# PSUM bank assignment of the expert hidden-layer matmuls in the first FFN, and the waits that guard bank reuse

A Trainium2 kernel in raw Bass, reviewed for correctness before it was run.

## The reference

~~~python
import numpy as np
import jax
import jax.numpy as jnp
def _softmax(x, axis=-1):
    return jax.nn.softmax(x, axis=axis)
def _gelu(x):
    return jax.nn.gelu(x, approximate=True)
def _silu(x):
    return jax.nn.silu(x)
def _sigmoid(x):
    return jax.nn.sigmoid(x)
def _layernorm(x, axis=-1, eps=1e-05):
    m = jnp.mean(x, axis=axis, keepdims=True)
    v = jnp.var(x, axis=axis, keepdims=True)
    return (x - m) / jnp.sqrt(v + eps)
def _scatter_add(tgt, idx, src, axis=0):
    return tgt.at[idx].add(src)
def _segment_sum(src, seg, n):
    return jax.ops.segment_sum(src, seg, n)
kernel_name = 'mk_xattn_ffn_d2_seqx_r8_d925c9'
def setup_inputs(seed: int=0):
    np.random.seed(seed)
    _w = jnp.asarray
    def _rec_inputs():
        import jax
        import jax.numpy as jnp
        _rk = jax.random.key(seed)
        x = -0.0001033 + 0.9999 * jax.random.normal(jax.random.fold_in(_rk, 1), (4, 512, 128), jnp.float32)
        _lenS = 512 - jax.random.randint(jax.random.fold_in(_rk, 7), (4,), 0, max(1, 512 // 4) + 1, jnp.int32)
        _lenS2 = 77 - jax.random.randint(jax.random.fold_in(_rk, 8), (4,), 0, max(1, 77 // 4) + 1, jnp.int32)
        _ctx_1024P = jax.random.normal(jax.random.fold_in(_rk, 11), (4, 16, 128), jnp.float32)
        _ctx_1024c = jax.random.dirichlet(jax.random.fold_in(_rk, 511), 0.3 * jnp.ones((16,), jnp.float32), (4, 77))
        _ctx_1024t = jnp.einsum('bsk,bkd->bsd', _ctx_1024c, _ctx_1024P)
        _ctx_1024t = _ctx_1024t * jax.lax.rsqrt(jnp.mean(jnp.square(_ctx_1024t)) + 1e-12) * 0.953939
        ctx_1024 = -0.000292821 + 1.00034 * (_ctx_1024t + 0.3 * jax.random.normal(jax.random.fold_in(_rk, 611), (4, 77, 128), jnp.float32))
        return (x, ctx_1024)
    x, ctx_1024 = _rec_inputs()
    def _L0_xattn_setup():
        import jax, jax.numpy as jnp
        import numpy as np
        from jax import lax
        B, T, F = (32, 128, 128)
        CONV_UNITS = 256
        SHORT_UNITS = 256
        RATE = 4
        key = jax.random.key(seed)
        k1, k2, k3 = jax.random.split(key, 3)
        inputs = jax.random.normal(k1, (B, T, F), dtype=jnp.float32)
        memory = jax.random.normal(k2, (B, CONV_UNITS + SHORT_UNITS, F), dtype=jnp.float32)
        conv_w = jax.random.normal(k3, (RATE, F, F), dtype=jnp.float32) * 0.02
        conv_b = jnp.zeros((F,), dtype=jnp.float32)
        return {'inputs': inputs, 'memory': memory, 'conv_w': conv_w, 'conv_b': conv_b, 'conv_units': CONV_UNITS, 'short_units': SHORT_UNITS, 'rate': RATE}
    _L0_xattn_all = _L0_xattn_setup()
    _L0_xattn_in = {k: v for k, v in _L0_xattn_all.items() if k in ('conv_w', 'conv_b')}
    del _L0_xattn_all
    def _L0_ffn_setup():
        import jax, jax.numpy as jnp
        import numpy as np
        E = 8
        K = 2
        key = jax.random.key(seed)
        ks = jax.random.split(key, 8)
        B, T, d = (4, 256, 128)
        h = 4 * d // E
        s = 0.02
        X = jax.random.normal(ks[0], (B, T, d), jnp.float32)
        routing_W = jax.random.normal(ks[1], (E, d), jnp.float32) * s
        expert_bias = jnp.zeros((E,), jnp.float32)
        sW1 = jax.random.normal(ks[2], (d, h), jnp.float32) * s
        sb1 = jnp.zeros((h,), jnp.float32)
        sW2 = jax.random.normal(ks[3], (h, d), jnp.float32) * s
        sb2 = jnp.zeros((d,), jnp.float32)
        rW1 = jax.random.normal(ks[4], (E, d, h), jnp.float32) * s
        rb1 = jnp.zeros((E, h), jnp.float32)
        rW2 = jax.random.normal(ks[5], (E, h, d), jnp.float32) * s
        rb2 = jnp.zeros((E, d), jnp.float32)
        return dict(X=X, routing_W=routing_W, expert_bias=expert_bias, sW1=sW1, sb1=sb1, sW2=sW2, sb2=sb2, rW1=rW1, rb1=rb1, rW2=rW2, rb2=rb2)
    _L0_ffn_all = _L0_ffn_setup()
    _L0_ffn_in = {k: v for k, v in _L0_ffn_all.items() if k in ('routing_W', 'expert_bias', 'sW1', 'sb1', 'sW2', 'sb2', 'rW1', 'rb1', 'rW2', 'rb2')}
    del _L0_ffn_all
    def _L1_xattn_setup():
        import jax, jax.numpy as jnp
        import numpy as np
        EMBED = 128
        HEADS = 16
        HEAD_DIM = EMBED // HEADS
        key = jax.random.key(seed)
        ks = jax.random.split(key, 11)
        B, S = (2, 256)
        scale = 1.0 / np.sqrt(EMBED)
        inp = {'Q': jax.random.normal(ks[0], (B, S, EMBED), jnp.float32), 'K': jax.random.normal(ks[1], (B, S, EMBED), jnp.float32), 'V': jax.random.normal(ks[2], (B, S, EMBED), jnp.float32), 'Wq': jax.random.normal(ks[3], (EMBED, EMBED), jnp.float32) * scale, 'bq': jnp.zeros((EMBED,), jnp.float32), 'Wk': jax.random.normal(ks[4], (EMBED, EMBED), jnp.float32) * scale, 'bk': jnp.zeros((EMBED,), jnp.float32), 'Wv': jax.random.normal(ks[5], (EMBED, EMBED), jnp.float32) * scale, 'bv': jnp.zeros((EMBED,), jnp.float32), 'Wo': jax.random.normal(ks[6], (EMBED, EMBED), jnp.float32) * scale, 'bo': jnp.zeros((EMBED,), jnp.float32)}
        return inp
    _L1_xattn_all = _L1_xattn_setup()
    _L1_xattn_in = {k: v for k, v in _L1_xattn_all.items() if k in ('Wq', 'bq', 'Wk', 'bk', 'Wv', 'bv', 'Wo', 'bo')}
    del _L1_xattn_all
    def _L1_ffn_setup():
        import jax, jax.numpy as jnp
        import numpy as np
        D_MODEL = 128
        EXPANSION = 4
        D_HIDDEN = D_MODEL * EXPANSION
        NUM_STAGES = int(np.log2(D_HIDDEN))
        def butterfly(y, weights, dim):
            lead = y.shape[:-1]
            for stage in range(weights.shape[0]):
                s = 2 ** stage
                nb = dim // (2 * s)
                yr = y.reshape(*lead, nb, 2, s)
                a = yr[..., 0, :]
                b = yr[..., 1, :]
                w = weights[stage].reshape(nb, s, 2, 2)
                na = w[..., 0, 0] * a + w[..., 0, 1] * b
                nb2 = w[..., 1, 0] * a + w[..., 1, 1] * b
                y = jnp.stack([na, nb2], axis=-2).reshape(*lead, dim)
            return y
        key = jax.random.key(seed)
        ks = jax.random.split(key, 6)
        B, S = (4, 256)
        x = jax.random.normal(ks[0], (B, S, D_MODEL), jnp.float32)
        W_exp = jax.random.normal(ks[1], (D_MODEL, D_HIDDEN), jnp.float32) * 0.02
        b_exp = jnp.zeros((D_HIDDEN,), jnp.float32)
        up_weights = jax.random.normal(ks[2], (NUM_STAGES, D_HIDDEN // 2, 2, 2), jnp.float32) * 0.02
        up_bias = jnp.zeros((D_HIDDEN,), jnp.float32)
        down_weights = jax.random.normal(ks[3], (NUM_STAGES, D_HIDDEN // 2, 2, 2), jnp.float32) * 0.02
        W_con = jax.random.normal(ks[4], (D_HIDDEN, D_MODEL), jnp.float32) * 0.02
        b_con = jnp.zeros((D_MODEL,), jnp.float32)
        down_bias = jnp.zeros((D_MODEL,), jnp.float32)
        return dict(x=x, W_exp=W_exp, b_exp=b_exp, up_weights=up_weights, up_bias=up_bias, down_weights=down_weights, W_con=W_con, b_con=b_con, down_bias=down_bias)
    _L1_ffn_all = _L1_ffn_setup()
    _L1_ffn_in = {k: v for k, v in _L1_ffn_all.items() if k in ('W_exp', 'b_exp', 'up_weights', 'up_bias', 'down_weights', 'W_con', 'b_con', 'down_bias')}
    del _L1_ffn_all
    return {'x': x, 'ctx_1024': ctx_1024, 'L0_xattn_conv_w': _L0_xattn_in['conv_w'], 'L0_xattn_conv_b': _L0_xattn_in['conv_b'], 'L0_ffn_routing_W': _L0_ffn_in['routing_W'], 'L0_ffn_expert_bias': _L0_ffn_in['expert_bias'], 'L0_ffn_sW1': _L0_ffn_in['sW1'], 'L0_ffn_sb1': _L0_ffn_in['sb1'], 'L0_ffn_sW2': _L0_ffn_in['sW2'], 'L0_ffn_sb2': _L0_ffn_in['sb2'], 'L0_ffn_rW1': _L0_ffn_in['rW1'], 'L0_ffn_rb1': _L0_ffn_in['rb1'], 'L0_ffn_rW2': _L0_ffn_in['rW2'], 'L0_ffn_rb2': _L0_ffn_in['rb2'], 'L1_xattn_Wq': _L1_xattn_in['Wq'], 'L1_xattn_bq': _L1_xattn_in['bq'], 'L1_xattn_Wk': _L1_xattn_in['Wk'], 'L1_xattn_bk': _L1_xattn_in['bk'], 'L1_xattn_Wv': _L1_xattn_in['Wv'], 'L1_xattn_bv': _L1_xattn_in['bv'], 'L1_xattn_Wo': _L1_xattn_in['Wo'], 'L1_xattn_bo': _L1_xattn_in['bo'], 'L1_ffn_W_exp': _L1_ffn_in['W_exp'], 'L1_ffn_b_exp': _L1_ffn_in['b_exp'], 'L1_ffn_up_weights': _L1_ffn_in['up_weights'], 'L1_ffn_up_bias': _L1_ffn_in['up_bias'], 'L1_ffn_down_weights': _L1_ffn_in['down_weights'], 'L1_ffn_W_con': _L1_ffn_in['W_con'], 'L1_ffn_b_con': _L1_ffn_in['b_con'], 'L1_ffn_down_bias': _L1_ffn_in['down_bias']}
def reference(x, ctx_1024, L0_xattn_conv_w, L0_xattn_conv_b, L0_ffn_routing_W, L0_ffn_expert_bias, L0_ffn_sW1, L0_ffn_sb1, L0_ffn_sW2, L0_ffn_sb2, L0_ffn_rW1, L0_ffn_rb1, L0_ffn_rW2, L0_ffn_rb2, L1_xattn_Wq, L1_xattn_bq, L1_xattn_Wk, L1_xattn_bk, L1_xattn_Wv, L1_xattn_bv, L1_xattn_Wo, L1_xattn_bo, L1_ffn_W_exp, L1_ffn_b_exp, L1_ffn_up_weights, L1_ffn_up_bias, L1_ffn_down_weights, L1_ffn_W_con, L1_ffn_b_con, L1_ffn_down_bias):
    import jax
    import jax.numpy as jnp
    def _L0_xattn_ref(inputs, memory, conv_w, conv_b, conv_units, short_units, rate):
        import jax, jax.numpy as jnp
        import numpy as np
        from jax import lax
        B, T, F = (32, 128, 128)
        CONV_UNITS = 256
        SHORT_UNITS = 256
        RATE = 4
        b, t, f = inputs.shape
        conv_mem = memory[:, :conv_units]
        short_mem = memory[:, -short_units:]
        old_memory = short_mem[:, :t]
        compression = lax.conv_general_dilated(old_memory, conv_w, window_strides=(rate,), padding='VALID', dimension_numbers=('NWC', 'WIO', 'NWC')) + conv_b
        tc = compression.shape[1]
        new_short = jnp.concatenate([short_mem[:, t:], inputs], axis=1)
        new_conv = jnp.concatenate([conv_mem[:, tc:], compression], axis=1)
        return jnp.concatenate([new_conv, new_short], axis=1)
    def _L0_ffn_ref(X, routing_W, expert_bias, sW1, sb1, sW2, sb2, rW1, rb1, rW2, rb2):
        import jax, jax.numpy as jnp
        import numpy as np
        E = 8
        K = 2
        B, T, d = X.shape
        shared = jax.nn.silu(X @ sW1 + sb1) @ sW2 + sb2
        logits = jnp.einsum('btd,ed->bte', X, routing_W) + expert_bias
        activation = jnp.sqrt(jax.nn.softplus(logits))
        top_vals, top_idx = jax.lax.top_k(activation, K)
        combine = jnp.sum(jax.nn.one_hot(top_idx, E, dtype=X.dtype) * top_vals[..., None], axis=-2)
        Xf = X.reshape(-1, d)
        cf = combine.reshape(-1, E)
        hdn = jax.nn.silu(jnp.einsum('nd,edh->enh', Xf, rW1) + rb1[:, None, :])
        y = jnp.einsum('enh,ehd->end', hdn, rW2) + rb2[:, None, :]
        routed = jnp.einsum('ne,end->nd', cf, y).reshape(B, T, d)
        return shared + routed
    def _L1_xattn_ref(Q, K, V, Wq, bq, Wk, bk, Wv, bv, Wo, bo):
        import jax, jax.numpy as jnp
        import numpy as np
        EMBED = 128
        HEADS = 16
        HEAD_DIM = EMBED // HEADS
        B, Sq, _ = Q.shape
        Sk = K.shape[1]
        q = Q @ Wq + bq
        k = K @ Wk + bk
        v = V @ Wv + bv
        q = q.reshape(B, Sq, HEADS, HEAD_DIM).transpose(0, 2, 1, 3)
        k = k.reshape(B, Sk, HEADS, HEAD_DIM).transpose(0, 2, 1, 3)
        v = v.reshape(B, Sk, HEADS, HEAD_DIM).transpose(0, 2, 1, 3)
        scores = jnp.einsum('bhqd,bhkd->bhqk', q, k) / jnp.sqrt(jnp.float32(HEAD_DIM))
        attn = jax.nn.softmax(scores, axis=-1)
        out = jnp.einsum('bhqk,bhkd->bhqd', attn, v)
        out = out.transpose(0, 2, 1, 3).reshape(B, Sq, EMBED)
        return out @ Wo + bo
    def _L1_ffn_ref(x, W_exp, b_exp, up_weights, up_bias, down_weights, W_con, b_con, down_bias):
        import jax, jax.numpy as jnp
        import numpy as np
        D_MODEL = 128
        EXPANSION = 4
        D_HIDDEN = D_MODEL * EXPANSION
        NUM_STAGES = int(np.log2(D_HIDDEN))
        def butterfly(y, weights, dim):
            lead = y.shape[:-1]
            for stage in range(weights.shape[0]):
                s = 2 ** stage
                nb = dim // (2 * s)
                yr = y.reshape(*lead, nb, 2, s)
                a = yr[..., 0, :]
                b = yr[..., 1, :]
                w = weights[stage].reshape(nb, s, 2, 2)
                na = w[..., 0, 0] * a + w[..., 0, 1] * b
                nb2 = w[..., 1, 0] * a + w[..., 1, 1] * b
                y = jnp.stack([na, nb2], axis=-2).reshape(*lead, dim)
            return y
        h = jnp.einsum('bsd,dh->bsh', x, W_exp) + b_exp
        h = butterfly(h, up_weights, D_HIDDEN)
        h = jax.nn.gelu(h + up_bias, approximate=False)
        h = butterfly(h, down_weights, D_HIDDEN)
        y = jnp.einsum('bsh,hd->bsd', h, W_con) + b_con
        return y + down_bias
    x = x + _L0_xattn_ref(ctx_1024, _layernorm(x, axis=-1), L0_xattn_conv_w, L0_xattn_conv_b, 256, 256, 4)
    x = x + _L0_ffn_ref(_layernorm(x, axis=-1), L0_ffn_routing_W, L0_ffn_expert_bias, L0_ffn_sW1, L0_ffn_sb1, L0_ffn_sW2, L0_ffn_sb2, L0_ffn_rW1, L0_ffn_rb1, L0_ffn_rW2, L0_ffn_rb2)
    x = x + _L1_xattn_ref(_layernorm(x, axis=-1), ctx_1024, ctx_1024, L1_xattn_Wq, L1_xattn_bq, L1_xattn_Wk, L1_xattn_bk, L1_xattn_Wv, L1_xattn_bv, L1_xattn_Wo, L1_xattn_bo)
    x = x + _L1_ffn_ref(_layernorm(x, axis=-1), L1_ffn_W_exp, L1_ffn_b_exp, L1_ffn_up_weights, L1_ffn_up_bias, L1_ffn_down_weights, L1_ffn_W_con, L1_ffn_b_con, L1_ffn_down_bias)
    return x
_drawn_inputs = setup_inputs
def setup_inputs(seed=0):
    import zlib
    import numpy as np
    out = dict(_drawn_inputs(seed))
    spreads = {'L0_xattn_conv_b': (0.0, 0.515),
     'L0_ffn_expert_bias': (0.0, 0.1),
     'L0_ffn_sb1': (0.0, 0.8),
     'L0_ffn_sb2': (0.0, 0.1),
     'L0_ffn_rb1': (0.0, 0.8),
     'L0_ffn_rb2': (0.0, 0.1),
     'L1_xattn_bq': (0.0, 0.498),
     'L1_xattn_bk': (0.0, 0.8),
     'L1_xattn_bv': (0.0, 0.1),
     'L1_xattn_bo': (0.0, 0.1),
     'L1_ffn_b_exp': (0.0, 0.1),
     'L1_ffn_up_bias': (0.0, 0.1),
     'L1_ffn_b_con': (0.0, 0.1),
     'L1_ffn_down_bias': (0.0, 0.1)}
    factors = {'L0_ffn_sW1': 4.588, 'L0_ffn_sW2': 4.213, 'L0_ffn_rW1': 3.427, 'L0_ffn_rW2': 3.126}
    for name, (base, spread) in spreads.items():
        noise = np.random.default_rng([zlib.crc32(name.encode()), seed]).standard_normal(out[name].shape)
        drawn = base * np.exp(spread * noise) if base else spread * noise
        out[name] = jnp.asarray(drawn.astype(out[name].dtype))
    for name, factor in factors.items():
        out[name] = (out[name] * factor).astype(out[name].dtype)
    return out
~~~

## The kernel before

This version passed the check below.

Parts that the change does not touch are left out, as marked.

~~~python
from contextlib import ExitStack
import concourse.bass as bass
from concourse import mybir
F32 = mybir.dt.float32
F32R = mybir.dt.float32r
BF16 = mybir.dt.bfloat16
ALU = mybir.AluOpType
ACT = mybir.ActivationFunctionType
AX = mybir.AxisListType
P = 128
EPS = 1e-5
def two_layer_block(nc, inp, out):
    x, ctx_in = inp["x"], inp["ctx_1024"]
    B, S, D = x.shape
    C = ctx_in.shape[1]
    NT = S // P
    RATE = inp["L0_xattn_conv_w"].shape[0]
    HALF = S // 2
    TC = (C - RATE) // RATE + 1
    E, HE = inp["L0_ffn_rb1"].shape
    NJ = E * HE // P
    HID = inp["L1_ffn_W_exp"].shape[1]
    NH = HID // P
    HEADS = 16
    HD = D // HEADS
    NG = D // 32
    HG = HEADS // NG
    SCALE = float(HD) ** -0.5
    NB = 3
    CUT1 = HALF - TC - P
    CUT3 = S - C - 3 * P
    CW = 96
    ctx = ExitStack()
    with ctx:
        def sb(name, shape, dt=F32):
            return ctx.enter_context(nc.sbuf_tensor(name, shape, dt))
        def sem(name):
            return ctx.enter_context(nc.semaphore(name))
        X = sb("X", [P, B, NT, D])
        XS = sb("XS", [P, B, NT, D])
# ... lines 41 to 47 left out
        nrm = sb("nrm", [P, 2, NT, D])
        nT = sb("nT", [P, 2, S])
        stat = sb("stat", [P, NT, 6])
        mv = sb("mv", [P, 2, NT, 2])
# ... lines 52 to 71 left out
        cols = sb("cols", [P, 32])
        w1 = sb("w1", [P, E * HE + HE])
        w2 = sb("w2", [P, NJ + 1, D])
        ebias = sb("ebias", [P, E])
# ... lines 76 to 96 left out
        wv = sb("wv", [P, D])
        wo = sb("wo", [P, D])
        bvb = sb("bvb", [P, D])
        bob = sb("bob", [P, D])
        bfin = sb("bfin", [P, D])
        bfin2 = sb("bfin2", [P, D])
        cx = sb("cx", [C, B, D])
        cxT = sb("cxT", [P, B * C])
        kf = sb("kf", [P, B * C])
        kh = sb("kh", [P, B * C], F32R)
        kl = sb("kl", [P, B * C], F32R)
        KR = sb("KR", [96, NG, B * C], F32R)
        hm = sb("hm", [96, HG])
        ones_p = sb("ones_p", [P, HG, C])
        KS = sb("KS", [P, NG, B, HG, C], F32R)
        VA = sb("VA", [C, B, HEADS, 32])
        qf = sb("qf", [P, S])
        qh = sb("qh", [P, 2, S], F32R)
        ql = sb("ql", [P, 2, S], F32R)
        QS = sb("QS", [P, 2, NG, S], F32R)
        nm = sb("nm", [P, NT, HEADS])
        mx = sb("mx", [P, NT, NG, 32], F32R)
        mT = sb("mT", [P, 2, S], F32R)
        RING = NJ
        expw = sil[0:C, 0:RING, :]
        US = sb("US", [P, 2, NG, S])
        rec = sb("rec", [P, 2, HEADS])
        an = sb("an", [P, NT, D])
        aT = sb("aT", [P, 2, S])
        wexp = sb("wexp", [P, HID])
        BW = sb("BW", [P, 3, 12, 2, 2])
        M = sb("M", [P, 2, 3, 8, 8])
        pa = sb("pa", [P, 2, 3, 32])
        pb = sb("pb", [P, 2, 3, 32])
        Mo = sb("Mo", [P, 3, 8, 8])
        MR = sb("MR", [P, 3, 2, NH, 8])
        mk0 = sb("mk0", [P, 16])
        mk1 = sb("mk1", [P, 2, 8])
        mk2 = sb("mk2", [P, 64])
        G0 = sb("G0", [P, 2, NH, P])
        G1 = sb("G1", [P, 2, NH, P])
        G2 = g[:, :, 0:NH, :].rearrange("p u t (v k) -> p u t v k", k=P)
        U = sb("U", [P, 2, NH, D + 2])
        V = sb("V", [P, 2, NH, D])
        wuh = sb("wuh", [P, HID], F32R)
        wul = mT[:, 0, :]
        nh, nl = qh, ql
        bup = sb("bup", [P, NH])
        bank = [ctx.enter_context(nc.psum_tensor(f"bank{i}", [P, S], F32)) for i in range(8)]
        bw_dram = nc.dram_tensor("bw_dram", (2, 4, 24, 32), F32, kind="Internal").ap()
        mid_dram = nc.dram_tensor("mid_dram", (8, P, 8), F32, kind="Internal").ap()
        mh_dram = nc.dram_tensor("mh_dram", (3, 2, HID, 8), F32, kind="Internal").ap()
        names = """ld_xc ld_conv ld_rows ld_w1 ld_w2 ld_bc ld_cx ld_wa ld_wk ld_wv ld_wexp ld_wcon bw_sorted ld_bw
        rows_z ident_ready consts_ready masks_ready cols_ps cols_ready pool_step dve_step act_step
        conv_ve conv_rstd conv_nrm conv_tp conv_T conv_ps s0_ve s0_ready xs_ready x1_done
        ve_ready rstd_ready ln_nrm tp_ps nT_ready logits_ps lg_ready compared ln_ready sp_ready
        beats_ready rank_ready a_ready cnat_z comb_ready combT_ps cT_ready combT_ready hid_ps silu_done gate_ps gated y_ps x2_done
        cxT_ps cxT_ready k_ps kf_ready k_split KR_ready KS_ready KS_ones v_ps VA_z VA_ready
        q_ps qf_ready q_split a_ps max_done mx_z mx_ready mT_ps mT_ready
        s_ps exp_done pv_done us_ready ut_ps an_ready anT_ps aT_ready o_ps bo_added x3_done
        ones_ready M_ready mid_stored M_sorted MR_ready G_ready wexpT_ps bf_ps bf_ready wup_ps wuh_ready wul_ready nl_ready bup_ready
        hid1_ps hid1_kept gelu_done y1_ps bfin_sum bfin_added x4_done stored""".split()
        s = {n: sem(n) for n in names}
        ld_x = [sem("ld_x_first"), sem("ld_x_rest")]
        ld_xs = [sem("ld_xs_first"), sem("ld_xs_rest")]
        ld_Q = [[sem(f"ld_Q{u}{q}") for q in range(NG)] for u in range(2)]
        ld_M = [sem(f"ld_M{u}") for u in range(2)]
        block = ctx.enter_context(nc.Block())
        R_RB1, R_SB1, R_BQ, R_BK, R_BE, R_UB, R_RW = 0, 4, 5, 6, 7, 11, 15
        NR = R_RW + E
        A_SLOTS = (1, 1, 2, 2, 3, 3, 4, 4, 5, 6, 6, 7, 7, 8, 9, 9)
        MT_SLOT = 10
        UT_SLOTS = (5, 6, 8, 9)
        EXP_SLOTS = (11, 12, 13, 14)
        GATE_BANKS = (4, 5, 2, 3)
        def T_SLOT(b):
            return 4 if b < 0 else 1
        def Q_SLOT(b):
            return 6 if b < 0 else 3
        def BF_SLOTS(b):
            return (1, 3, 12) if b < 0 else (11, 13, 15)
        def T_BANK(k):
            return 0 if k < 2 * B else 2 if k < 2 * B + 2 else 4 + k % 2
        def A_BANK(k):
            return 2 + k % (4 if k < NT * NG else 2)
        def BF_BANK(k, part):
            return ((6, 7, 6) if k == 0 else (2, 3, 2))[part]
        @block.sync
        def _(sp_):
            dma = sp_.dma_start
            def load_shifted(b0, b1):
                bs = slice(b0, b1)
                for t in range(2):
                    dma(XS[:, bs, t, :], x[bs, TC + P * t:TC + P * t + P, :].rearrange("b p d -> p b d")).then_inc(ld_xs[b0 > 0], 16)
                dma(XS[:, bs, 2, :], x[bs, HALF + C:HALF + C + P, :].rearrange("b p d -> p b d")).then_inc(ld_xs[b0 > 0], 16)
                dma(XS[0:CUT3, bs, 3, :], x[bs, HALF + C + P:S, :].rearrange("b p d -> p b d")).then_inc(ld_xs[b0 > 0], 16)
                dma(XS[CUT3:P, bs, 3, :], ctx_in[bs, :, :].rearrange("b p d -> p b d")).then_inc(ld_xs[b0 > 0], 16)
            def load_stream(b0, b1):
                dma(X[:, b0:b1, :, :].rearrange("p b t d -> p (b t) d"),
                    x[b0:b1].rearrange("b (t p) d -> p (b t) d", p=P)).then_inc(ld_x[b0 > 0], 16)
            def row(name):
                return inp[name].rearrange("(a d) -> a d", a=1)
            for b in range(B):
                dma(xc[TC * b:TC * b + TC, :, :],
                    x[b, HALF:HALF + TC * RATE, :].rearrange("(j r) d -> j r d", r=RATE)).then_inc(s["ld_xc"], 16)
            load_shifted(0, 1)
            load_stream(0, 1)
            dma(convw[:, :, :], inp["L0_xattn_conv_w"].rearrange("r i o -> i r o")).then_inc(s["ld_conv"], 16)
            dma(convb[:, :], row("L0_xattn_conv_b")).then_inc(s["ld_conv"], 16)
            load_shifted(1, B)
            dma(cx[:, :, :], ctx_in.rearrange("b c d -> c b d")).then_inc(s["ld_cx"], 16)
            sp_.wait_ge(s["rows_z"], 1)
            for r, src in ((R_RW, inp["L0_ffn_routing_W"]), (R_RB1, inp["L0_ffn_rb1"].rearrange("(j e) h -> j (e h)", j=NJ)),
                           (R_BQ, row("L1_xattn_bq")), (R_BK, row("L1_xattn_bk")),
                           (R_BE, inp["L1_ffn_b_exp"].rearrange("(a d) -> a d", d=P)),
                           (R_UB, inp["L1_ffn_up_bias"].rearrange("(a d) -> a d", d=P))):
                dma(rows[r:r + src.shape[0], :], src).then_inc(s["ld_rows"], 16)
            dma(rows[R_SB1:R_SB1 + 1, 0:HE], row("L0_ffn_sb1")).then_inc(s["ld_rows"], 16)
            dma(ebias[:, :], row("L0_ffn_expert_bias").broadcast_to((P, E))).then_inc(s["ld_rows"], 16)
            dma(w1[:, 0:E * HE].rearrange("p (e h) -> p e h", e=E), inp["L0_ffn_rW1"].rearrange("e d h -> d e h")).then_inc(s["ld_w1"], 16)
            dma(w1[:, E * HE:], inp["L0_ffn_sW1"]).then_inc(s["ld_w1"], 16)
            dma(wk[:, :], inp["L1_xattn_Wk"]).then_inc(s["ld_wk"], 16)
            load_stream(1, B)
            dma(wv[:, :], inp["L1_xattn_Wv"]).then_inc(s["ld_wv"], 16)
            dma(bvb[:, :], row("L1_xattn_bv").broadcast_to((P, D))).then_inc(s["ld_wv"], 16)
            dma(w2[:, 0:NJ, :], inp["L0_ffn_rW2"].rearrange("e h d -> (e h) d").rearrange("(j p) d -> p j d", p=P)).then_inc(s["ld_w2"], 16)
            dma(w2[0:HE, NJ, :], inp["L0_ffn_sW2"]).then_inc(s["ld_w2"], 16)
            dma(w2[HE:HE + E, NJ, :], inp["L0_ffn_rb2"]).then_inc(s["ld_w2"], 16)
            dma(w2[HE + E:HE + E + 1, NJ, :], row("L0_ffn_sb2")).then_inc(s["ld_w2"], 16)
            W = [inp["L1_ffn_up_weights"], inp["L1_ffn_down_weights"]]
            for u in range(2):
                dma(bw_dram[u].rearrange("k n f -> n k f"),
                    W[u][3:6].rearrange("m (a k c) r s -> (m a) k (c r s)", a=8, k=4)).then_inc(s["bw_sorted"], 16)
            for t, n in ((wq, "Wq"), (wo, "Wo")):
                dma(t[:, :], inp["L1_xattn_" + n]).then_inc(s["ld_wa"], 16)
            for u in range(2):
                g64 = slice(64 * u, 64 * u + 64)
                dma(BW[g64, 0, :, :, :].rearrange("g (m k) r c -> g m (k r c)", m=3),
                    W[u][0:3].rearrange("m (g k) r c -> g m (k r c)", k=4)).then_inc(s["ld_bw"], 16)
                dma(BW[g64, 2, :, :, :].rearrange("g n r c -> g n (r c)"),
                    W[u][6:9].rearrange("m (k g) r c -> g (m k) (r c)", k=4)).then_inc(s["ld_bw"], 16)
            sp_.wait_ge(s["bw_sorted"], 32)
            for u in range(2):
                dma(BW[64 * u:64 * u + 64, 1, :, :, :].rearrange("g n r c -> g n (r c)"),
                    bw_dram[u].rearrange("k n f -> (k n f)").rearrange("(n g f) -> g n f", g=64, f=4)).then_inc(s["ld_bw"], 16)
            dma(wexp[:, :], inp["L1_ffn_W_exp"]).then_inc(s["ld_wexp"], 16)
            dma(V[:, 0, :, :], inp["L1_ffn_W_con"].rearrange("(t p) d -> p t d", p=P)).then_inc(s["ld_wcon"], 16)
            for t, n in ((bob, "L1_xattn_bo"), (bfin, "L1_ffn_b_con"), (bfin2, "L1_ffn_down_bias")):
                dma(t[:, :], row(n).broadcast_to((P, D))).then_inc(s["ld_bc"], 16)
# ... lines 246 to 431 left out
                    block_stage(1)
                if b == 2:
                    block_stage(2)
                    blocks_out()
                    head_keys((0,))
                    gp.memset(mx[:, :, :, :].bitcast(F32), 0.0).then_inc(s["mx_z"], 1)
            head_keys((1, 2, 3))
            pool.wait_ge(s["MR_ready"], 16 * 3)
            digit_matrix(0, 0)
            rstd_of(B + 1)
            pool.wait_ge(s["y_ps"], B)
            digit_matrix(1, 2)
            digit_matrix(0, 1)
            digit_matrix(1, 1)
            pool.wait_ge(s["ld_bc"], 48)
            add_row(0, B + 1, bob, "bo_added")
            digit_matrix(0, 2)
            digit_matrix(1, 0)
            add_row(1, B + 2, bob, "bo_added")
            gp.tensor_tensor(bfin[:, :], bfin[:, :], bfin2[:, :], ALU.add).then_inc(s["bfin_sum"], 1)
            for b in range(2, B):
                rstd_of(B + b)
                add_row(b, B + b + 1, bob, "bo_added")
            pool.wait_ge(s["bfin_sum"], 1)
            for b in range(B):
                rstd_of(2 * B + b)
                add_row(b, 2 * B + b + 1, bfin, "bfin_added")
        @block.scalar
        def _(act_):
            sc = nc.scalar
            n = [0]
            def step(ins):
                n[0] += 1
                ins.then_inc(s["act_step"], 1)
                act_.wait_ge(s["act_step"], n[0])
            def copy_nT(k):
                act_.wait_ge(s["tp_ps"], k + 1)
                to = nT if k < 2 * B else nh
                sc.copy(to[:, k % 2, :], bank[T_BANK(k)][:, :]).then_inc(s["nT_ready"], 1)
            def copy_q(b):
                act_.wait_ge(s["q_ps"], b + 1)
                if b >= 1:
                    act_.wait_ge(s["q_split"], b)
                sc.activation(qf[:, :], bank[min(b, 1)][:, :], ACT.Identity, bias=cols[:, R_BQ:R_BQ + 1]).then_inc(s["qf_ready"], 1)
            def shift_rows(b):
                act_.wait_ge(s["s0_ready"], b + 1)
                for t in range(NT):
                    last = sc.activation(XS[:, b, t, :], XS[:, b, t, :], ACT.Identity, scale=sscale[:, b, t:t + 1], bias=sbias[:, b, t:t + 1])
                last.then_inc(s["xs_ready"], 1)
            sc.preload_act_table_set("natural_log_exp_and_others")
            act_.wait_ge(s["conv_tp"], 1)
            act_.wait_ge(s["consts_ready"], 1)
            sc.copy(cpad[:, :, :, CUT1:P].rearrange("p b r j -> p r b j"),
                    bank[5][:, 0:RATE * B * TC].rearrange("p (r b j) -> p r b j", r=RATE, b=B)).then_inc(s["conv_T"], 1)
            shift_rows(0)
            act_.wait_ge(s["cxT_ps"], 1)
            sc.copy(cxT[:, :], bank[5][:, 0:B * C]).then_inc(s["cxT_ready"], 1)
            shift_rows(1)
            act_.wait_ge(s["cols_ps"], 1)
            sc.copy(cols[:, 0:NR], bank[7][:, 0:NR]).then_inc(s["cols_ready"], 1)
            copy_nT(0)
            for b in range(B):
                if b:
                    sc.preload_act_table_set("natural_log_exp_and_others")
                act_.wait_ge(s["lg_ready"], b + 1)
                step(sc.activation(el[:, :, :], nlg[:, :, :], ACT.Exp))
                sc.activation(rt[:, :, :], el[:, :, :], ACT.Ln, bias=1.0).then_inc(s["ln_ready"], 1)
                for j in range(NJ + 1):
                    if b == 0 and j == NJ:
                        act_.wait_ge(s["k_ps"], 1)
                        sc.activation(kf[:, :], bank[7][:, 0:B * C], ACT.Identity, bias=cols[:, R_BK:R_BK + 1]).then_inc(s["kf_ready"], 1)
                    if b and j == NJ:
                        copy_nT(b + 1)
                    act_.wait_ge(s["hid_ps"], (NJ + 1) * b + j + 1)
                    hb = bank[2 + ((NJ + 1) * b + j) % 2]
                    if j < NJ:
                        if b >= 1:
                            act_.wait_ge(s["gated"], NJ * (2 * b - 1) + j + 1)
                        sc.activation(sil[:, j, :], hb[:, :], ACT.Silu,
                                      bias=cols[:, R_RB1 + j:R_RB1 + j + 1]).then_inc(s["silu_done"], 1)
                    else:
                        if b >= 2:
                            act_.wait_ge(s["y_ps"], b - 1)
                        sc.activation(g[0:HE, b % 2, NJ, :], hb[0:HE, :], ACT.Silu,
                                      bias=cols[0:HE, R_SB1:R_SB1 + 1]).then_inc(s["silu_done"], 1)
                act_.wait_ge(s["combT_ps"], b + 1)
                sc.copy(cT24[:, :], bank[6][0:NB * E, 0:S // 2].bitcast(BF16)).then_inc(s["cT_ready"], 1)
                sc.copy(g[HE:HE + E + 1, b % 2, NJ, :], bank[1][HE:HE + E + 1, :]).then_inc(s["combT_ready"], 1)
                if b == 0:
                    copy_nT(b + 1)
                if b + 2 < B:
                    shift_rows(b + 2)
                if b >= 2:
                    if b == B - 1:
                        copy_q(0)
                    act_.wait_ge(s["ones_ready"], 1)
                    for gq in (2 * b - 4, 2 * b - 3):
                        last = sc.copy(KS[96:128, gq, :, :, :].rearrange("p b i c -> p b (i c)"),
                                       ones_p[96:128, :, :].rearrange("p i c -> p (i c)").unsqueeze(1).broadcast_to((32, B, HG * C)))
                    last.then_inc(s["KS_ones"], 1)
            act_.wait_ge(s["wexpT_ps"], 1)
            sc.copy(U[:, 0, :, 0:D], bank[7][:, :].rearrange("p (t d) -> p t d", t=NH))
            sc.copy(U[:, 0, :, D:D + 2], cols[:, R_BE:R_BE + NH].unsqueeze(2).broadcast_to((P, NH, 2))).then_inc(s["bf_ready"], 1)
            def copy_butterfly(c):
                k, part = divmod(c, 3)
                act_.wait_ge(s["bf_ps"], c + 1)
                if part < 2:
                    sc.copy(U[:, (k + 1) % 2, 2 * part:2 * part + 2, :],
                            bank[BF_BANK(k, part)][:, 0:2 * (D + 2)].rearrange("p (t d) -> p t d", t=2)).then_inc(s["bf_ready"], 1)
                else:
                    sc.copy(V[:, (k + 1) % 2, :, :], bank[BF_BANK(k, part)][:, :].rearrange("p (t d) -> p t d", t=NH)).then_inc(s["bf_ready"], 1)
            def weights_of(h):
                act_.wait_ge(s["s_ps"], h + 1)
                if h >= RING:
                    act_.wait_ge(s["pv_done"], h - RING + 1)
                sc.activation(expw[:, h % RING, :], bank[4 + h % 2][0:C, :], ACT.Exp, scale=SCALE).then_inc(s["exp_done"], 1)
            def copy_values(q):
                act_.wait_ge(s["pv_done"], HG * (q + 1))
                if q >= 2 * NG:
                    act_.wait_ge(s["ut_ps"], NT * (q // NG - 1))
                sc.copy(US[:, q // NG % 2, q % NG, :], bank[6 + q % 2][:, :]).then_inc(s["us_ready"], 1)
            for b in range(-1, B):
                for i in range(HEADS):
                    if b >= 0:
                        h = HEADS * b + i
                        weights_of(h)
                        if h >= HG and h % HG == 1:
                            copy_values(h // HG - 1)
                    if i == T_SLOT(b) and b + 2 < B:
                        copy_nT(B + b + 2)
                    if i == Q_SLOT(b) and b + 2 < B:
                        copy_q(b + 2)
                    if i == MT_SLOT and b + 1 < B:
                        act_.wait_ge(s["mT_ps"], b + 2)
                        if b >= 1:
                            act_.wait_ge(ld_M[(b + 1) % 2], 16 * NG * ((b + 1) // 2))
                        sc.copy(mT[:, (b + 1) % 2, :], bank[0][:, :]).then_inc(s["mT_ready"], 1)
                    if b <= 1 and i in BF_SLOTS(b):
                        copy_butterfly(3 * (b + 1) + BF_SLOTS(b).index(i))
                    if b == 2 and i == MT_SLOT + 1:
                        act_.wait_ge(s["wup_ps"], 1)
                        sc.copy(wuh[:, :], bank[2][:, :]).then_inc(s["wuh_ready"], 1)
                    if i == 8 and b == B - 1:
                        copy_nT(2 * B)
                    if i == 15 and b >= 1:
                        act_.wait_ge(s["anT_ps"], b)
                        sc.copy(aT[:, (b - 1) % 2, :], bank[0][:, :]).then_inc(s["aT_ready"], 1)
            copy_values(NG * B - 1)
            def gelu(k):
# ... lines 581 to 602 left out
        def _(dve):
# ... lines 604 to 697 left out
            def gate(b, half):
                for j in range(NJ):
                    if half == 0:
                        dve.wait_ge(s["gate_ps"], NJ * b + j + 1)
                        dve.wait_ge(s["silu_done"], (NJ + 1) * b + j + 1)
                        if b >= 2:
                            dve.wait_ge(s["y_ps"], b - 1)
# ... lines 705 to 766 left out
            def maximum(b, k):
# ... lines 768 to 770 left out
                v.tensor_reduce(nm[:, t, HG * gq:HG * gq + HG], bank[A_BANK(k)][:, 0:HG * C].rearrange("p (i c) -> p i c", i=HG),
                                axis=AX.X, op=ALU.max, negate=True).then_inc(s["max_done"], 1)
            def split_max(b):
                dve.wait_ge(s["max_done"], NT * NG * (b + 1))
# ... lines 775 to 802 left out
            for b in range(-1, B):
                for i in range(MT_SLOT):
# ... lines 805 to 816 left out
                    if i in UT_SLOTS and b >= 1:
                        divide(b - 1, UT_SLOTS.index(i))
                if b + 1 < B:
                    split_max(b + 1)
# ... lines 821 to 844 left out
            add_o(B - 1)
            dve.wait_ge(s["x3_done"], B)
            stream_moments(B - 1, 3 * B - 1)
            low_terms(2 * B + 2)
            scale_rows(B - 1, 3 * B - 1)
            for b in range(B):
                if b == 1:
                    low_terms(3 * B - 1)
                dve.wait_ge(s["y1_ps"], b + 1)
                dve.wait_ge(s["bfin_added"], b + 1)
                add_to_stream(b, bank[6 + b % 2], "x4_done")
        @block.tensor
        def _(pe):
            mm, tp = nc.tensor.matmul, nc.tensor.transpose
            def compress(b):
                cb = bank[6 if b else 4]
                for r in range(RATE):
                    mm(cb[:, P * b:P * b + P], cpad[:, b, r, :], convw[:, r, :], start=(r == 0), stop=False)
                mm(cb[:, P * b:P * b + P], convm[:, :], convb[:, :], start=False, stop=True).then_inc(s["conv_ps"], 1)
            pe.wait_ge(s["ident_ready"], 1)
            pe.wait_ge(s["conv_nrm"], 1)
            for r in range(RATE):
                last = tp(bank[5][:, r * B * TC:(r + 1) * B * TC], xcn[:, r, :], ident[0:B * TC, 0:B * TC])
            last.then_inc(s["conv_tp"], 1)
            pe.wait_ge(s["ld_conv"], 32)
            pe.wait_ge(s["conv_T"], 1)
            compress(0)
            pe.wait_ge(s["ld_cx"], 16)
            for b_ in range(B):
                last = tp(bank[5][:, C * b_:C * b_ + C], cx[:, b_, :], ident[0:C, 0:C])
            last.then_inc(s["cxT_ps"], 1)
            compress(1)
            compress(2)
            pe.wait_ge(s["ld_rows"], 16 * 8)
            tp(bank[7][:, 0:NR], rows[0:NR, :], ident[0:NR, 0:NR]).then_inc(s["cols_ps"], 1)
            def transposed_rows(k):
                pe.wait_ge(s["ln_nrm"], k + 1)
                for t in range(NT):
                    last = tp(bank[T_BANK(k)][:, P * t:P * t + P], nrm[:, k % 2, t, :], ident[:, :])
                last.then_inc(s["tp_ps"], 1)
            def route(b):
                pe.wait_ge(s["nT_ready"], b + 1)
                if b == 0:
                    pe.wait_ge(s["cols_ready"], 1)
                for t in range(NT):
                    last = mm(bank[0][:, E * t:E * t + E], nT[:, b % 2, P * t:P * t + P], cols[:, R_RW:R_RW + E], start=True, stop=True)
                last.then_inc(s["logits_ps"], 1)
            def query(b):
                pe.wait_ge(s["nT_ready"], B + b + 1)
                if b == 0:
                    pe.wait_ge(s["ld_wa"], 32)
                mm(bank[min(b, 1)][:, :], wq[:, :], nT[:, (B + b) % 2, :], start=True, stop=True).then_inc(s["q_ps"], 1)
            transposed_rows(0)
            compress(3)
            route(0)
            for b in range(B):
                u = b % 2
                if b == 0:
                    pe.wait_ge(s["ld_w1"], 32)
                for j in range(NJ + 1):
                    if b == 0 and j == 2:
                        pe.wait_ge(s["ld_wk"], 16)
                        pe.wait_ge(s["cxT_ready"], 1)
                        mm(bank[7][:, 0:B * C], wk[:, :], cxT[:, :], start=True, stop=True).then_inc(s["k_ps"], 1)
                    if b == 0 and j == NJ:
                        pe.wait_ge(s["ld_wv"], 32)
                        for b_ in range(B):
                            last = mm(bank[5][0:C, D * b_:D * b_ + D], cxT[:, C * b_:C * b_ + C], wv[:, :], start=True, stop=True)
                        last.then_inc(s["v_ps"], 1)
                    if b and j == NJ:
                        pe.wait_ge(s["compared"], b + 1)
                        transposed_rows(b + 1)
                    k = (NJ + 1) * b + j
                    m = P if j < NJ else HE
                    if j >= 2:
                        pe.wait_ge(s["silu_done"], k - 1)
                    mm(bank[2 + k % 2][0:m, :], w1[:, P * j:P * j + m], nT[:, u, :], start=True, stop=True).then_inc(s["hid_ps"], 1)
                pe.wait_ge(s["comb_ready"], b + 1)
                if b == 0:
                    pe.wait_ge(s["masks_ready"], 1)
                    pe.wait_ge(s["x1_done"], 2)
                else:
                    pe.wait_ge(s["x2_done"], b)
                for t in range(NT):
                    tp(bank[1][0:CW, P * t:P * t + P], cnat[:, t, :], ident[:, :])
                    last = tp(bank[6][0:NB * E, P // 2 * t:P // 2 * t + P // 2].bitcast(BF16), c24[:, t, :, :].rearrange("p s e -> p (s e)"), identb[:, :])
                last.then_inc(s["combT_ps"], 1)
                if 1 <= b < B - 1:
                    route(b + 1)
                elif b:
                    query(0)
                pe.wait_ge(s["cT_ready"], b + 1)
                if b == 0:
                    pe.wait_ge(s["VA_ready"], 1)
                for j in range(NJ):
                    if j >= 2:
                        pe.wait_ge(s["silu_done"], (NJ + 1) * (b + 1))
                    mm(bank[GATE_BANKS[j]][:, :], sel[:, 2 * j:2 * j + 2, :].rearrange("p e h -> p (e h)"), cT24[:, :],
                       start=True, stop=True).then_inc(s["gate_ps"], 1)
                if b == 1:
                    pe.wait_ge(s["ld_wexp"], 16)
                    pe.wait_ge(s["kf_ready"], 1)
                    for t in range(NH):
                        last = tp(bank[7][:, P * t:P * t + P], wexp[:, P * t:P * t + P], ident[:, :])
                    last.then_inc(s["wexpT_ps"], 1)
                if b == 0:
                    pe.wait_ge(s["ld_w2"], 64)
                    pe.wait_ge(s["compared"], b + 1)
                    transposed_rows(b + 1)
                pe.wait_ge(s["combT_ready"], b + 1)
                for t in range(NT):
                    if b == 0 and t == 1:
                        route(b + 1)
                    for j in [NJ] + list(range(NJ)):
                        kk = P if j < NJ else HE + E + 1
                        if t % 2 == 0 and j < NJ:
                            pe.wait_ge(s["gated"], NJ * (2 * b + t // 2) + j + 1)
                        last = mm(bank[6][:, P * t:P * t + P], g[0:kk, u, j, P * t:P * t + P], w2[0:kk, j, :],
                                  start=(j == NJ), stop=(j == NJ - 1))
                last.then_inc(s["y_ps"], 1)
            def butterfly(c):
                k, part = divmod(c, 3)
                if part == 0:
                    if k == 0:
                        pe.wait_ge(s["x2_done"], B)
                    else:
                        pe.wait_ge(s["max_done"], NT * NG * (k + 1))
                    pe.wait_ge(s["bf_ready"], 1 + max(3 * k - 1, 0))
                    pe.wait_ge(s["G_ready"], 2 * k + 1)
                if part == 2:
                    pe.wait_ge(s["G_ready"], 2 * k + 2)
                    pe.wait_ge(s["bf_ready"], 1 + 3 * k + 1)
                    if k == 0:
                        pe.wait_ge(s["ld_wcon"], 16)
                up = part < 2
                src, d = (U[:, k % 2, :, :], k) if up else (V[:, k % 2, :, :], 2 - k)
                w, o = D + 2 if up else D, bank[BF_BANK(k, part)]
                for i, t in enumerate((2 * part, 2 * part + 1) if up else range(NH)):
                    for t_ in (range(NH) if d == 2 else (t,)):
                        m = G2[:, 1 - up, t_, t, :] if d == 2 else (G0, G1)[d][:, 1 - up, t, :]
                        last = mm(o[:, w * i:w * i + w], m, src[:, t_, :], start=(t_ == 0 or d < 2), stop=(t_ == NH - 1 or d < 2))
                last.then_inc(s["bf_ps"], 1)
            def score(b, k):
                gq, t = divmod(k, NT)
                u = b % 2
                if k == 0 and b == 0:
                    pe.wait_ge(s["gated"], 2 * NJ * B)
                if k == 0 and b:
                    pe.wait_ge(s["bf_ready"], 1 + 3 * b)
                if t == 0:
                    pe.wait_ge(ld_Q[u][gq], 48 * (b // 2 + 1))
                    pe.wait_ge(s["KS_ready"], B * gq + b + 1)
                k += NT * NG * b
                n_ = 2 if b else 4
                if k >= n_:
                    pe.wait_ge(s["max_done"], k - n_ + 1)
                mm(bank[A_BANK(k)][:, 0:HG * C], QS[0:96, u, gq, P * t:P * t + P],
                   KS[0:96, gq, b, :, :].rearrange("p i c -> p (i c)"), start=True, stop=True).then_inc(s["a_ps"], 1)
            def shifted_score(h):
                b, i = divmod(h, HEADS)
                gq = i // HG
                if i == 0:
                    pe.wait_ge(ld_M[b % 2], 16 * NG * (b // 2 + 1))
                if h == 0:
                    pe.wait_ge(s["KS_ones"], 2)
                    pe.wait_ge(s["x2_done"], B)
                if h >= 2:
                    pe.wait_ge(s["exp_done"], h - 1)
                mm(bank[4 + h % 2][0:C, :], KS[:, gq, b, i % HG, :], QS[:, b % 2, gq, :], start=True, stop=True).then_inc(s["s_ps"], 1)
            def weighted(h):
                b, i = divmod(h, HEADS)
                q, at = h // HG, 32 * (h % HG)
                pe.wait_ge(s["exp_done"], h + 1)
                if q >= 2:
                    pe.wait_ge(s["us_ready"], q - 1)
                mm(bank[6 + q % 2][at:at + 32, :], VA[:, b, i, :], expw[:, h % RING, :], start=True, stop=True).then_inc(s["pv_done"], 1)
            def rows_of_values(b, t):
                pe.wait_ge(s["us_ready"], NG * (b + 1))
# ... lines 1023 to 1038 left out
            def project(b):
                pe.wait_ge(s["aT_ready"], b + 1)
                for t in range(NT):
                    last = mm(bank[1][:, P * t:P * t + P], aT[:, b % 2, P * t:P * t + P], wo[:, :], start=True, stop=True)
                last.then_inc(s["o_ps"], 1)
            def maxima_by_rows(b):
# ... lines 1045 to 1050 left out
            def expand(k):
# ... lines 1052 to 1058 left out
                o, w = bank[2 + k % 2][:, :], slice(P * j, P * j + P)
                mm(o, wuh[:, w], nh[:, b % 2, :], start=True, stop=False)
                mm(o, wul[:, w], nh[:, b % 2, :], start=False, stop=False)
                mm(o, wuh[:, w], nl[:, b % 2, :], start=False, stop=True).then_inc(s["hid1_ps"], 1)
            for b in range(-1, B):
                for i in range(HEADS):
# ... lines 1065 to 1080 left out
                    if b <= 1 and i in BF_SLOTS(b):
                        butterfly(3 * (b + 1) + BF_SLOTS(b).index(i))
                    if b == 2 and i == MT_SLOT + 1:
                        pe.wait_ge(s["bf_ready"], 1 + 9)
# ... lines 1085 to 1089 left out
                    if b >= 1:
                        if i in UT_SLOTS:
                            rows_of_values(b - 1, UT_SLOTS.index(i))
                    if i == MT_SLOT and b + 1 < B:
                        maxima_by_rows(b + 1)
                    if b >= 1 and i == 15:
                        attended(b - 1)
                    if b == B - 1:
# ... lines 1098 to 1100 left out
                        if i in EXP_SLOTS:
                            expand(EXP_SLOTS.index(i))
            weighted(HEADS * B - 2)
            weighted(HEADS * B - 1)
# ... lines 1105 to 1114 left out
            for b in range(B):
# ... lines 1116 to 1122 left out
                for t in range(NT):
                    for j in range(NH):
                        if t == 0:
                            pe.wait_ge(s["gelu_done"], NH * b + j + 1)
                        last = mm(bank[6 + b % 2][:, P * t:P * t + P], g[:, b % 2, j, P * t:P * t + P], V[:, 1, j, :], start=(j == 0), stop=(j == NH - 1))
                    if b == 0 and t == 1:
                        project(B - 1)
# ... lines 1130 to 1133 left out
def kernel(**inputs):
# ... lines 1135 to 1139 left out
    for name, a in inputs.items():
        a = np.ascontiguousarray(a)
        arrays[f"in_{name}"] = a
        aps[name] = nc.dram_tensor(f"in_{name}", a.shape, mybir.dt.from_np(a.dtype), kind="ExternalInput").ap()
    shape = arrays["in_x"].shape
    out = nc.dram_tensor("out_x", shape, F32, kind="ExternalOutput").ap()
# ... lines 1146 to 1149 left out
~~~

## The change

The hidden-layer matmuls of the routed FFN took banks 2 and 3 alternately by a running count. The new table `HID_BANKS` gives the first batch a third bank, 4, which is idle at that point, so the tensor engine can run further ahead of the Silu evacuations. Later batches keep two banks in a fixed pattern. The wait before each matmul is derived from the table, and the gate matmuls wait for all Silus of the batch because bank 4 now holds a hidden tile as well.

~~~diff
--- before.py
+++ after.py
@@ -167,8 +167,9 @@
         A_SLOTS = (1, 1, 2, 2, 3, 3, 4, 4, 5, 6, 6, 7, 7, 8, 9, 9)
         MT_SLOT = 10
         UT_SLOTS = (5, 6, 8, 9)
         EXP_SLOTS = (11, 12, 13, 14)
+        HID_BANKS = (2, 3, 4, 2, 3), (2, 3, 2, 3, 2)
         GATE_BANKS = (4, 5, 2, 3)
         def T_SLOT(b):
             return 4 if b < 0 else 1
         def Q_SLOT(b):
@@ -502,9 +503,9 @@
                         sc.activation(kf[:, :], bank[7][:, 0:B * C], ACT.Identity, bias=cols[:, R_BK:R_BK + 1]).then_inc(s["kf_ready"], 1)
                     if b and j == NJ:
                         copy_nT(b + 1)
                     act_.wait_ge(s["hid_ps"], (NJ + 1) * b + j + 1)
-                    hb = bank[2 + ((NJ + 1) * b + j) % 2]
+                    hb = bank[HID_BANKS[b > 0][j]]
                     if j < NJ:
                         if b >= 1:
                             act_.wait_ge(s["gated"], NJ * (2 * b - 1) + j + 1)
                         sc.activation(sil[:, j, :], hb[:, :], ACT.Silu,
@@ -915,11 +916,12 @@
                         pe.wait_ge(s["compared"], b + 1)
                         transposed_rows(b + 1)
                     k = (NJ + 1) * b + j
                     m = P if j < NJ else HE
-                    if j >= 2:
-                        pe.wait_ge(s["silu_done"], k - 1)
-                    mm(bank[2 + k % 2][0:m, :], w1[:, P * j:P * j + m], nT[:, u, :], start=True, stop=True).then_inc(s["hid_ps"], 1)
+                    banks = HID_BANKS[b > 0]
+                    if banks[j] in banks[:j]:
+                        pe.wait_ge(s["silu_done"], (NJ + 1) * b + banks.index(banks[j]) + 1)
+                    mm(bank[banks[j]][0:m, :], w1[:, P * j:P * j + m], nT[:, u, :], start=True, stop=True).then_inc(s["hid_ps"], 1)
                 pe.wait_ge(s["comb_ready"], b + 1)
                 if b == 0:
                     pe.wait_ge(s["masks_ready"], 1)
                     pe.wait_ge(s["x1_done"], 2)
@@ -935,11 +937,10 @@
                     query(0)
                 pe.wait_ge(s["cT_ready"], b + 1)
                 if b == 0:
                     pe.wait_ge(s["VA_ready"], 1)
+                pe.wait_ge(s["silu_done"], (NJ + 1) * (b + 1))
                 for j in range(NJ):
-                    if j >= 2:
-                        pe.wait_ge(s["silu_done"], (NJ + 1) * (b + 1))
                     mm(bank[GATE_BANKS[j]][:, :], sel[:, 2 * j:2 * j + 2, :].rearrange("p e h -> p (e h)"), cT24[:, :],
                        start=True, stop=True).then_inc(s["gate_ps"], 1)
                 if b == 1:
                     pe.wait_ge(s["ld_wexp"], 16)
~~~

## The check

The check is the build for the chip, then a run in the instruction-level simulator with its race detector on. The run must end, and the outputs must be finite and agree with the reference within bounds. The ways it can end:

A. it passes
B. a data race: two accesses to the same memory (SBUF, PSUM or DRAM) that nothing orders, a PSUM bank conflict among them
C. a semaphore race: a wait that different increments can meet, or an increment or clear that is not ordered with a wait and can change what the wait sees
D. deadlock or hang: instructions wait on each other for ever, whether the build finds the cycle, the simulator stops, or the run times out
E. NaN or inf turns up in an output or on the way
F. wrong values: finite, but they differ from the reference by more than the check allows
G. a read of memory that was never written or still holds another tile's data, or an access out of bounds
H. the build refuses the kernel: no space, an operand or instruction that the hardware rules do not allow, or a check of the builder such as low-precision accumulation
I. the chip stops the program with an error

## The review, before the run

Sizes: B=4, NJ=4, so each batch has five hidden matmuls and five `silu_done` increments. Silu j of batch b brings the count to 5b+j+1.

**Bank choice on both engines.** PE writes `bank[banks[j]]` and ACT reads `bank[HID_BANKS[b > 0][j]]`. Both use the same table and index, so the right tile is read. Safe.

**Batch 0, banks (2,3,4,2,3).**
- j=3 reuses bank 2, first used at j=0, and waits for 1. j=4 reuses bank 3 and waits for 2. Both are exact.
- Bank 4 at j=2 last held `compress(0)`. Normalising batch 0 needs x1, which consumes that bank. PE passes `ln_nrm` in `transposed_rows(0)` and `nT_ready` in `route(0)` first. The consumer's lines are left out, but the data dependence orders it.

**Gates.** Gate 0 overwrites bank 4. The hoisted `pe.wait_ge(s["silu_done"], (NJ + 1) * (b + 1))` covers the batch 0 Silu of j=2. It cannot deadlock, because ACT issues all five Silus before the copy that raises `cT_ready`, which PE already awaits. Bank 5 is still guarded by `VA_ready`.

**Across batches.** Hidden j=0 and j=1 of batch b+1 overwrite gate banks 2 and 3. The y matmuls at t=2 have waited for `gated` up to 8b+8, so DVE has finished reading. Starting every later batch at bank 2 is therefore safe.

**Batches 1 to 3, banks (2,3,2,3,2).** This is the place that deserves the least trust. The wait is `(NJ + 1) * b + banks.index(banks[j]) + 1`, and `index` returns the first occurrence.
- j=2: bank 2, index 0, waits for 5b+1. Correct.
- j=3: bank 3, index 1, waits for 5b+2. Correct.
- j=4: bank 2, index 0 again, waits for 5b+1. The last user of bank 2 is j=2, whose Silu brings the count to 5b+3. The old code waited for k-1 = 5b+3.

For b=1 the matmul needs `silu_done >= 8` and asks for 6. The strongest earlier wait in that batch is 7, from j=3. PE may write `bank[2][0:64, :]` while ACT still reads `bank[2][:, :]` for j=2. It is the same bank and the same partitions. The Trainium skill's PSUM page says a TensorE write together with a ScalarE read on one bank and quadrant raises a collision.

**Can another path order the pair?** Between j=3 and j=4, PE also waits for `compared` at b+1 and, in `transposed_rows(b+1)`, for `ln_nrm` at b+2.
- By name and placement, the first covers the routing logits in bank 0 and the second the next normalised rows. Neither needs Silu j=2 of batch b.
- DVE consumes `silu_done` in `gate`, after `gate_ps`, which PE raises later than j=4.
- In this window ACT increments only `silu_done`, and `copy_nT(b+1)` follows Silu j=3.

No visible chain runs from Silu j=2 to matmul j=4.

**Timing.** Matmul j=3 and four transposes lie between, so Silu j=2 probably ends in time and the numbers would probably be right. That is luck, not order. A detector that follows semaphores should report the pair in batch 1.

**Other points.** Semaphore totals do not change: five `hid_ps` and five `silu_done` per batch. Shapes, dtypes and start/stop flags are as before. Indexing a tuple by a bool is legal. The weaker wait adds no cycle. After the loop, `score` waits for `gated` at 32 before taking banks 2 and 3.

Chances: A 0.11, B 0.83, C 0.01, D 0.01, E 0.005, F 0.02, G 0.005, H 0.005, I 0.005.

Forecast: B

## The result

The version failed with a data race.

~~~text
PsumBankConflict: PSUM bank conflict (core 0): Activation READ(bank2) and the earlier PE WRITE(bank2) both use PSUM bank 2, partitions 0-31, and nothing orders them: the earlier instruction is PE instruction #96 and engine Activation is only synchronized with PE instructions through #90. Two engines may not access one 2048-byte PSUM bank within the same 32-partition quadrant at the same time, reads included and whether or not their bytes overlap (here partitions 0-63 on PE and 0-127 on Activation): the bank is one single-ported RAM per partition and the hardware does not arbitrate. On trn2 the NEFF runs to completion and NRT reports TRAINIUM_NC_ERROR_TYPE_PSUM_COLLISION (NRT_EXEC_COMPLETED_WITH_ERR, code 1004), a colliding read can return corrupted data and a colliding Activation or DVE write is mostly dropped; measured for every pairing of a PE write, an Activation read or write and a DVE read or write in one block, clean across quadrants and across banks. Order the two with a semaphore wait, or put them on different banks. (neuron-cc's scheduler fences such pairs, in a pass concourse does not run; Tile serializes the accesses to each PSUM bank.)
Prior Instruction I-1959 :  PE Matmult wait:S[silu_done]>=6 out=[dt.float32@bank2_set:[[512, 64], [1, 512]]] in=[dt.float32@nT_set+512:[[1024, 128], [1, 512]], dt.float32@w1_set+512:[[576, 128], [1, 64]]] start_tensor_calc=True stop_tensor_calc=True tile_size=(128, 64) tile_position=(0, 0)  update:S[hid_ps]++1
Current Instruction I-572 : ACT Activation wait:S[gated]>=7 out=[dt.float32@sil_set+1024:[[2048, 128], [1, 512]]] in=[dt.float32@bank2_set:[[512, 128], [1, 512]], dt.float32@cols_set+2:[[32, 128], [1, 1]], 1, 0] func=ActivationFunctionType.Silu  update:S[silu_done]++1
~~~

## The repair

A later version passed the same check. Against the failing version:

~~~diff
--- before.py
+++ after.py
@@ -162,19 +162,19 @@
         ld_Q = [[sem(f"ld_Q{u}{q}") for q in range(NG)] for u in range(2)]
         ld_M = [sem(f"ld_M{u}") for u in range(2)]
         block = ctx.enter_context(nc.Block())
         R_RB1, R_SB1, R_BQ, R_BK, R_BE, R_UB, R_RW = 0, 4, 5, 6, 7, 11, 15
         NR = R_RW + E
         A_SLOTS = (1, 1, 2, 2, 3, 3, 4, 4, 5, 6, 6, 7, 7, 8, 9, 9)
         MT_SLOT = 10
         UT_SLOTS = (5, 6, 8, 9)
         EXP_SLOTS = (11, 12, 13, 14)
-        HID_BANKS = (2, 3, 4, 2, 3), (2, 3, 2, 3, 2)
+        HID_BANKS = (2, 3, 4, 2, 3), (2, 3, 4, 5, 2)
         GATE_BANKS = (4, 5, 2, 3)
         def T_SLOT(b):
             return 4 if b < 0 else 1
         def Q_SLOT(b):
             return 6 if b < 0 else 3
         def BF_SLOTS(b):
             return (1, 3, 12) if b < 0 else (11, 13, 15)
         def T_BANK(k):
             return 0 if k < 2 * B else 2 if k < 2 * B + 2 else 4 + k % 2
@@ -906,19 +906,19 @@
                     if b == 0 and j == 2:
                         pe.wait_ge(s["ld_wk"], 16)
                         pe.wait_ge(s["cxT_ready"], 1)
                         mm(bank[7][:, 0:B * C], wk[:, :], cxT[:, :], start=True, stop=True).then_inc(s["k_ps"], 1)
                     if b == 0 and j == NJ:
                         pe.wait_ge(s["ld_wv"], 32)
                         for b_ in range(B):
                             last = mm(bank[5][0:C, D * b_:D * b_ + D], cxT[:, C * b_:C * b_ + C], wv[:, :], start=True, stop=True)
                         last.then_inc(s["v_ps"], 1)
-                    if b and j == NJ:
+                    if b and j == 2:
                         pe.wait_ge(s["compared"], b + 1)
                         transposed_rows(b + 1)
                     k = (NJ + 1) * b + j
                     m = P if j < NJ else HE
                     banks = HID_BANKS[b > 0]
                     if banks[j] in banks[:j]:
                         pe.wait_ge(s["silu_done"], (NJ + 1) * b + banks.index(banks[j]) + 1)
                     mm(bank[banks[j]][0:m, :], w1[:, P * j:P * j + m], nT[:, u, :], start=True, stop=True).then_inc(s["hid_ps"], 1)
                 pe.wait_ge(s["comb_ready"], b + 1)
~~~

## Which parts matter

Each of these was run through the same check:

- only the part of the repair at lines 171 to 171 (from `HID_BANKS = (2, 3, 4, 2, 3), (2, 3, 2, 3, 2)`) of the failing version: passed the check
- only the part of the repair at lines 915 to 915 (from `if b and j == NJ:`) of the failing version: failed with a data race, as before

## Why

The fault is in the derived wait:

`pe.wait_ge(s["silu_done"], (NJ + 1) * b + banks.index(banks[j]) + 1)`

`banks.index(...)` finds the first use of a bank in the batch. A matmul that reuses a bank must wait for the Silu of the last earlier use. The two agree only if a bank appears at most twice. The row for later batches, `(2, 3, 2, 3, 2)`, uses bank 2 three times.

With NJ = 4, Silu j of batch b brings `silu_done` to 5b+j+1. In batch 1:

- j=2 on bank 2 waits for 6, which is Silu j=0. Correct.
- j=3 on bank 3 waits for 7, which is Silu j=1. Correct.
- j=4 on bank 2 waits for 6 again. It needs 8, which is Silu j=2. The old line waited for k-1 = 8.

The message shows this pair:

- The PE instruction waits for `silu_done` >= 6, reads `w1_set+512` (P·4, so j=4) and `nT_set+512` (u=1, an odd batch), and writes 64 partitions. A wait of 6 at j=4 means b=1.
- The Activation waits for `gated` >= 7, which is NJ·(2b-1)+j+1 with b=1 and j=2. It writes `sil_set+1024`, also j=2.

The numbers #90 and #96 fit as well. The Silu waits for `hid_ps` >= 8, raised by matmul j=2. After that matmul come j=3, four transposes and j=4. If only matmuls and transposes are numbered, that is six steps. The waits inside this window, for `compared` and `ln_nrm`, do not carry the end of Silu j=2 to PE. By the arithmetic batches 2 and 3 have the same gap, 11 against 13 and 16 against 18; the tool stopped at batch 1. Batch 0 uses no bank three times and is sound.

The line-171 part alone passed, so the new row `(2, 3, 4, 5, 2)` is the cure. Banks 4 and 5 are first uses in the batch. Their former holders are the gate tiles of the batch before, which DVE has finished reading: the y matmuls at t=2 waited for `gated` up to 8b+8 of that batch. Bank 2 is reused once, at j=4, and its wait of 5b+1 now names its true last reader. The gates that later overwrite banks 4 and 5 follow the hoisted wait for all five Silus. This removes the missing order and does not merely hide it from the checker.

The line-915 part, `if b and j == 2:`, moves the transposes ahead of matmul j=2. Alone it failed as before, because it puts no wait on Silu j=2. It has nothing to do with the fault.

The `index` expression is unchanged in the repair, so a row with one bank three times can lose this order again, unless another wait happens to cover it. Taking the last earlier use instead should also cure the old row (not run).

The message calls the PE write the earlier access. Whether that is clock order or only the detector's order of processing is not shown, so the evidence does not settle whether Silu j=2 would have read overwritten data in that run.

## On a chip

It can do harm on a chip. The Trainium skill's PSUM page reports that a TensorE write overlapping a ScalarE read in one bank and quadrant ends the run with status 1004 and mostly spoils the read, and by the code a write landing before the read would hand Silu j=2 the wrong tile in partitions 0-63. Whether the two overlap in time on a chip is not run.

## The review in hindsight

The forecast was right, and so was the pair of instructions. The deciding step was working j=4 of the later batches with numbers: "For b=1 the matmul needs `silu_done >= 8` and asks for 6." The tool printed that wait of 6 and the 64-partition write to bank 2. The search for another ordering path was also needed, since a wait of 8 anywhere between j=3 and j=4 would have closed the gap.

One step is weak: "so Silu j=2 probably ends in time and the numbers would probably be right." No durations were worked out. By the code Silu j=2 becomes free to start at about the time matmul j=3 does, since both follow Silu j=1. The ScalarE page's figures give it roughly 0.7 µs for 512 columns with a pointer bias, and the time of matmul j=3 and the four transposes was not set against it, so no margin was shown. The message names the PE write as the earlier access, which does not favour the guess, though it may be only processing order.

## What to carry to other kernels

When a wait is derived from a table of buffers, it must name the last earlier user of the buffer. A lookup that returns the first user is right only while no buffer appears three times, so work every row and every entry with real counts. Where a formula replaces an explicit wait, compare old and new values trip by trip: here 5b+3 became 5b+1 at one entry. For PSUM, guard by bank and quadrant, and do not count on other instructions in between to give enough time.
